# A change to a kernel

A Trainium2 kernel in raw Bass. Each change is traced through the code before it is run; then its result is given, and at the end why.

## The inputs

The reference program's inputs, by name, type and shape:

~~~text
r_bottom_output: float32 [2048, 128]
ids: int32 [2048, 26]
tbl_0: float32 [1250, 128]
tbl_1: float32 [12500, 128]
tbl_2: float32 [1250, 128]
tbl_3: float32 [12500, 128]
tbl_4: float32 [125000, 128]
tbl_5: float32 [1250, 128]
tbl_6: float32 [1000, 128]
tbl_7: float32 [1250, 128]
tbl_8: float32 [12500, 128]
tbl_9: float32 [1250, 128]
tbl_10: float32 [12500, 128]
tbl_11: float32 [12500, 128]
tbl_12: float32 [1250, 128]
tbl_13: float32 [12500, 128]
tbl_14: float32 [1000, 128]
tbl_15: float32 [12500, 128]
tbl_16: float32 [12500, 128]
tbl_17: float32 [1000, 128]
tbl_18: float32 [1250, 128]
tbl_19: float32 [1250, 128]
tbl_20: float32 [1000, 128]
tbl_21: float32 [1000, 128]
tbl_22: float32 [1250, 128]
tbl_23: float32 [1250, 128]
tbl_24: float32 [1250, 128]
tbl_25: float32 [1250, 128]
W_top1: float32 [479, 512]
b_top1: float32 [512]
W_top2: float32 [512, 256]
b_top2: float32 [256]
W_top3: float32 [256, 1]
~~~

## The kernel

This version passes the check below. Lines that stand in the diff are not repeated here, as marked.

~~~python
import concourse.bass as bass
from concourse import mybir
from contextlib import ExitStack
P = 128
BATCH = 2048
TILES = BATCH // P
D = 128
TABLES = 26
SLOTS = TABLES + 1
PAD = 32
GRP = P // 4
NG = SLOTS - 1
N1, N2 = 512, 256
C1 = N1 // P
PAIRS = SLOTS * (SLOTS - 1) // 2
HALF = SLOTS // 2
CHUNKS = [min(P, PAIRS - P * c) for c in range(-(-PAIRS // P))]
ROUND = 4
GROUPS_PER_STEP = 8
GRAM_STEPS = GRP // GROUPS_PER_STEP
ROWS = 3 * PAD + SLOTS
PAIR = 2 * P
PARTS = 3
def pair_row(f, g):
    return f * SLOTS - f * (f + 1) // 2 + g - f - 1
def w1_pieces():
    runs = [(NG * (HALF - r) - HALF + r, NG - r, pair_row(r, r + 1)) for r in range(HALF + 1)]
    runs += [(NG * (HALF - r) - HALF, r, pair_row(NG - r, NG - r + 1)) for r in range(1, HALF)]
    pieces = []
    for at, count, row in runs:
        while count:
            inside = min(count, P - at % P)
            pieces.append((at // P, at % P, inside, row))
            at, count, row = at + inside, count - inside, row + inside
    return pieces
def rounds_of(slots):
    runs = []
    for k in slots:
        if runs and runs[-1][-1] == k - 1 and len(runs[-1]) < ROUND:
            runs[-1].append(k)
        else:
            runs.append([k])
    rounds = []
    for run in runs:
        if rounds and sum(map(len, rounds[-1])) + len(run) <= ROUND:
            rounds[-1].append(run)
        else:
            rounds.append([run])
    return rounds
def build(nc, bottom, ids, tables, w1, b1, w2, b2, w3, out):
    fp32, bf16, fp16, i16 = mybir.dt.float32, mybir.dt.bfloat16, mybir.dt.float16, mybir.dt.int16
    ALU = mybir.AluOpType
    ACT = mybir.ActivationFunctionType
    hot_rows = min(tbl.shape[0] for tbl in tables)
    hot = [f for f in range(TABLES) if tables[f].shape[0] == hot_rows]
    HOT = len(hot)
    HC = -(-hot_rows // P)
    HP = hot_rows // HC
    assert HC * HP == hot_rows and hot_rows <= 2048
    hot_slots = rounds_of([1 + f for f in hot])
    rounds = rounds_of([k for k in range(SLOTS) if k - 1 not in hot])
    ROUNDS = len(rounds)
    COLUMNS = SLOTS - HOT
# ... lines 64 to 69 stand in the diff
        def sb(name, shape, dt=fp32):
            return ctx.enter_context(nc.sbuf_tensor(name, shape, dt))
        def ps(name, shape, dt=fp32):
            return ctx.enter_context(nc.psum_tensor(name, shape, dt))
        def sem(name):
            return ctx.enter_context(nc.semaphore(name))
        ident = sb("ident", [P, P])
        ident_bf = sb("ident_bf", [P, P], bf16)
        ident_fp16 = sb("ident_fp16", [P, P], fp16)
        ids_all = sb("ids_all", [P, TILES, TABLES], mybir.dt.int32)
        ids_hot = sb("ids_hot", [P, HOT, TILES], fp16)
        ids_wide = sb("ids_wide", [P, HOT, BATCH], fp16)
# ... lines 82 to 88 stand in the diff
        X = [sb(f"X{s}", [P, COLUMNS, D]) for s in range(2)]
        XT = [sb(f"XT{s}", [P, P, PAD]) for s in range(2)]
        gram_sb = sb("gram_sb", [P, NG, GRP])
        Z = sb("Z", [P, NG, PAD])
        folded = sb("folded", [P, HALF + 1, NG])
        fill_mask = sb("fill_mask", [P, HALF - 1, HALF - 1])
        ZT = sb("ZT", [P, len(CHUNKS), P])
        bottomT = [sb(f"bottomT{s}", [P, P]) for s in range(2)]
        XT16 = [x[:].rearrange("d p f -> d (p f)").bitcast(i16).rearrange("d (p c) -> d p c", p=P) for x in XT]
        w1_sb = sb("w1_sb", [P, len(CHUNKS) + 1, N1])
        w2_sb = sb("w2_sb", [P, C1, N2])
# ... lines 100 to 106 stand in the diff
        ysum = sb("ysum", [P, 1])
        y = sb("y", [P, TILES])
# ... lines 109 to 116 stand in the diff
        mask_ones = sem("mask_ones")
        mask_ready = sem("mask_ready")
        folded_high = sem("folded_high")
        folded_all = sem("folded_all")
        bottomt_moved = sem("bottomt_moved")
        ident_zero = sem("ident_zero")
        ident_ready = sem("ident_ready")
        pads_zero = sem("pads_zero")
        w1_in = sem("w1_in")
        w2_in = sem("w2_in")
        vecs_in = sem("vecs_in")
        xt_full = [sem(f"xt_full{k}") for k in range(2)]
        xt_moved = [sem(f"xt_moved{k}") for k in range(2)]
        gram_full = sem("gram_full")
        gram_dve = sem("gram_dve")
        gram_act = sem("gram_act")
        z_ready = sem("z_ready")
        zt_full = sem("zt_full")
# ... lines 135 to 142 stand in the diff
        y_ready = sem("y_ready")
        y_out = sem("y_out")
        all_ids_in = sem("all_ids_in")
        ids_hot_ready = sem("ids_hot_ready")
        idents_cast = sem("idents_cast")
        rows_counted = sem("rows_counted")
        rows_wide = sem("rows_wide")
        tab_in = [sem(f"tab_in{u}") for u in range(HOT)]
        tab_cast = [sem(f"tab_cast{k}") for k in range(2)]
        tab_rest = sem("tab_rest")
        tab_last = sem("tab_last")
        wide_full = sem("wide_full")
        wide_moved = sem("wide_moved")
        onehot_ready = sem("onehot_ready")
        hot_full = sem("hot_full")
        hot_moved = sem("hot_moved")
        hot_steps = sem("hot_steps")
        hot_placed = sem("hot_placed")
        load_steps = sem("load_steps")
        gather_steps = sem("gather_steps")
        fold_steps = sem("fold_steps")
        block = ctx.enter_context(nc.Block())
        def slots_of(r):
            return [k for run in rounds[r] for k in run]
        def tables_of(r):
            return [k - 1 for k in slots_of(r) if k > 0]
        moves = [sum(len(rounds[r]) for r in range(k, ROUNDS, 2)) for k in range(2)]
        hot_moves, u0 = [], 0
        for rnd in hot_slots:
            for run in rnd:
                hot_moves.append((u0, run))
                u0 += len(run)
        def moves_before(r):
            return sum(len(rounds[q]) for q in range(r % 2, r, 2))
        def wait(eng, s, value):
            if not (isinstance(value, int) and value <= 0):
                eng.wait_ge(s, value)
        def pipeline(eng, step):
            last = TILES // 2 - 1
            step(0, 0, 0, False, True)
            step(1, 0, 1, True, True)
            with eng.Fori(1, last) as n:
                step(2 * n, n, 0, True, True)
                step(2 * n + 1, n, 1, True, True)
# ... lines 187 to 195 stand in the diff
        def _(sp):
            def load_tile(t, s):
                wait(sp, xt_full[1], per_bank[1] * (t - 1))
                sp.sem_inc(load_steps, 1)
                sp.dma_start(idx[s][:], ids_v[:, t, :]).then_inc(ids_in[s], 16)
                sp.dma_start(X[s][:, 0, :], bottom_v[:, t, :]).then_inc(bottom_in[s], 16)
            load_tile(0, 0)
            sp.dma_start(ids_all[:], ids_v).then_inc(all_ids_in, 16)
            for u, f in enumerate(hot):
                sp.dma_start(tab[u], tables[f].rearrange("(p c) d -> p (c d)", p=HP)).then_inc(tab_in[u], 16)
            load_tile(1, 1)
# ... lines 207 to 214 stand in the diff
                load_tile(2 * n, 0)
                load_tile(2 * n + 1, 1)
            sp.wait_ge(y_ready, TILES)
            sp.dma_start(out.rearrange("(p t) o -> p (t o)", t=TILES), y[:]).then_inc(y_out, 16)
            sp.wait_ge(y_out, 16)
        w1_loads = 1 + len(w1_pieces())
        @block.gpsimd
        def _(pool):
            def gather(t, n, s):
                pool.wait_ge(ids_in[s], 16 * (n + 1))
                wait(pool, xt_full[1], per_bank[1] * (t - 1))
                pool.sem_inc(gather_steps, 1)
                for r in range(ROUNDS):
                    for f in tables_of(r):
                        column = first_column[r] + slots_of(r).index(1 + f)
                        pool.indirect_dma_start(X[s][:, column, :], None, tables[f],
                                                bass.IndirectOffsetOnAxis(idx[s][:, f:f + 1], 0)
                                                ).then_inc(gathered[s][r], 16)
            pool.memset(ident[:], 0.0).then_inc(ident_zero, 1)
            pool.wait_ge(ident_zero, 1)
            pool.affine_select(out=ident[:], in_=ident[:], compare_op=ALU.not_equal, fill=1.0, base=0,
                               pattern=[[-1, P]], channel_multiplier=1).then_inc(ident_ready, 1)
            pool.memset(fill_mask[:], 1.0).then_inc(mask_ones, 1)
            pool.wait_ge(mask_ones, 1)
            pool.affine_select(out=fill_mask[:], in_=fill_mask[:], compare_op=ALU.is_ge, fill=0.0,
                               base=HALF - 2, pattern=[[-1, HALF - 1], [-1, HALF - 1]], channel_multiplier=0).then_inc(mask_ready, 1)
            pool.iota(row_number[:], pattern=[[1, HC]], base=0, channel_multiplier=HC,
                      allow_small_or_imprecise_dtypes=True).then_inc(rows_counted, 1)
            gather(0, 0, 0)
            gather(1, 0, 1)
            with pool.Fori(1, TILES // 2) as n:
                gather(2 * n, n, 0)
                gather(2 * n + 1, n, 1)
        @block.tensor
        def _(pe):
            def spread_ids(k_from, k_to):
                for k in range(k_from, k_to):
                    u, four = k % HOT, k // HOT
                    wait(pe, wide_moved, k - 3)
                    for j in range(4):
                        t = 4 * four + j
                        mm = pe.matmul(spread_banks[k % 4][:, P * j:P * (j + 1)],
                                       ids_hot[:, u, t:t + 1].to_broadcast([P, P]), ident_fp16[:],
                                       start=True, stop=True)
                    mm.then_inc(wide_full, 1)
            def lookup(m, u, part_from, part_to):
                if part_from == 0:
                    pe.wait_ge(onehot_ready, HOT * m + u + 1)
                    wait(pe, hot_moved, HOT * m + u)
# ... lines 264 to 270 stand in the diff
                half = PARTS * HC // 2
                lookup(m, j // 2, half * (j % 2), half * (j % 2 + 1))
            def transposes(t, n, s, r):
                k = r % 2
                if r == 0:
                    pe.wait_ge(bottom_in[s], 16 * (n + 1))
                pe.wait_ge(gathered[s][r], 16 * len(tables_of(r)) * (n + 1))
                wait(pe, xt_moved[k], moves[k] * t + moves_before(r))
                for j in range(len(slots_of(r))):
                    halves = X[s][:, first_column[r] + j, :].bitcast(bf16).rearrange("p (d h) -> p h d", h=2)
                    for h in range(2):
                        mm = pe.transpose(xt_ps[k][:, 2 * j + h, :], halves[:, h, :], ident_bf[:])
                mm.then_inc(xt_full[k], 1)
            def gram(t, s, r):
                if r == 0:
# ... lines 286 to 351 stand in the diff
                gram(t, s, 2)
# ... lines 353 to 358 stand in the diff
            pe.wait_ge(pads_zero, 3)
            spread_ids(0, HOT)
            for u in range(HOT):
                pe.wait_ge(tab_cast[0], u + 1)
# ... lines 363 to 380 stand in the diff
                dst = XT16[s][:, :, 2 * run[0]:2 * (run[0] + m)].rearrange("d (grp q) c -> d c q grp", q=4)
# ... lines 382 to 402 stand in the diff
                dve.wait_ge(z_ready, t + 1)
                wait(dve, zt_full, t)
                dve.tensor_copy(folded[:], Z[:, :, HALF::-1].rearrange("p g f -> p f g")).then_inc(folded_high, 1)
                dve.wait_ge(folded_high, t + 1)
                dve.sem_inc(fold_steps, 1)
                first = PAD * (HALF - 1) + HALF + 1 + PAD + 1
                low = Z[:].rearrange("p g f -> p (g f)")[:, first:first + (PAD + 1) * (HALF - 1)]
                dve.copy_predicated(folded[:, 1:HALF, 0:HALF - 1], fill_mask[:].bitcast(mybir.dt.int32),
                                    low.rearrange("p (r c) -> p r c", c=PAD + 1)[:, :, 0:HALF - 1]
# ... lines 412 to 434 stand in the diff
                                         accum_out=ysum[:]).then_inc(prod_done, 1)
                dve.wait_ge(prod_done, t + 1)
                dve.tensor_copy(y[:, bass.ds(t, 1)], ysum[:]).then_inc(y_ready, 1)
# ... lines 438 to 459 stand in the diff
            dve.memset(t_ps[:], 0.0).then_inc(pads_zero, 1)
# ... lines 461 to 472 stand in the diff
                dve.tensor_tensor(tab[u], tab[u], tab_parts[:, u, 0, :], ALU.subtract).then_inc(tab_rest, 1)
            after_part0(0)
            for u in range(HOT):
                if u + 1 < HOT:
                    after_part0(u + 1)
# ... lines 478 to 486 stand in the diff
        @block.scalar
        def _(act):
# ... lines 489 to 542 stand in the diff
                act.wait_ge(tab_in[u], 16)
                act.copy(tab_parts[:, u, 0, :], tab[u]).then_inc(tab_cast[0], 1)
            def keep_spread(k):
                act.wait_ge(wide_full, k + 1)
                u, four = k % HOT, k // HOT
                act.copy(ids_wide[:, u, 4 * P * four:4 * P * (four + 1)], spread_banks[k % 4]
                         ).then_inc(wide_moved, 1)
            part0(0)
            part0(1)
            keep_spread(0)
            for u in range(HOT):
                act.wait_ge(tab_rest, u + 1)
                act.copy(tab_parts[:, u, 1, :], tab[u]).then_inc(tab_cast[1], 1)
                if u + 2 < HOT:
                    part0(u + 2)
                if u + 1 < HOT:
# ... lines 559 to 570 stand in the diff
    import numpy as _np
    import concourse.bacc as _bacc
    from concourse import mybir as _mybir
    from concourse.bass_utils import run_bass_kernel_spmd as _run
    nc = _bacc.Bacc("TRN2", target_bir_lowering=False, num_devices=1)
    arrays, dram = {}, {}
    for name in _INS:
        a = _np.ascontiguousarray(inputs[name])
        arrays[f"in_{name}_dram"] = a
        dram[name] = nc.dram_tensor(f"in_{name}_dram", a.shape, _mybir.dt.from_np(a.dtype),
                                    kind="ExternalInput").ap()
    out = nc.dram_tensor("out_0_dram", (BATCH, 1), _mybir.dt.float32, kind="ExternalOutput").ap()
    build(nc, dram["r_bottom_output"], dram["ids"], [dram[f"tbl_{f}"] for f in range(TABLES)],
          dram["W_top1"], dram["b_top1"], dram["W_top2"], dram["b_top2"], dram["W_top3"], out)
    r = _run(nc, [arrays], core_ids=[0])
    return r.results[0]["out_0_dram"]
~~~

## The check

Each version is built for the chip and then run in the instruction-level simulator with its race detector on. The run must end, and the outputs must be finite and agree with the reference within bounds. A version can fail by a data race, a semaphore race, a deadlock, NaN or inf, wrong values, a read of memory that it has not written, or a refusal by the build. The simulator fills memory that was never written with NaN and refuses most reads of bytes that still belong to an earlier tile. The race detector takes semaphore waits and drains, with what follows from them, as order. Queue order serves between TensorE's matmuls and transposes, except in the row-tile case below; on another engine it does not order a compute instruction's write after an earlier compute instruction's read, whatever the distance. It also counts as data races, when nothing orders them, two engines on one PSUM bank and 32-partition quadrant, reads included; two matmuls from different row tiles of one tiling mode into one bank and quadrant; and two Pool instructions in which different Q7 cores both read or both write the same 16 partitions, the cores being counted from each operand's start partition. A wait on an engine's compute instruction covers its earlier compute instructions. Most reads of SBUF or PSUM bytes last written under another tensor's name are refused, padding included.

## Change 1, to the kernel above

~~~diff
--- before.py
+++ after.py
@@ -64,6 +64,8 @@
     per_bank = ((ROUNDS + 1) // 2, ROUNDS // 2)
     first_column = [sum(len(run) for rnd in rounds[:r] for run in rnd) for r in range(ROUNDS)]
     hot_buffer = [u % 2 if u < HOT - 1 or HOT % 2 == 0 else 2 for u in range(HOT)]
+    hot_buffers = max(hot_buffer) + 1
+    first_buffer = [u % hot_buffers for u in range(HOT)]
     bottom_v = bottom.rearrange("(p t) d -> p t d", t=TILES)
     ids_v = ids.rearrange("(p t) f -> p t f", t=TILES)
     with ExitStack() as ctx:
@@ -82,7 +84,7 @@
         row_number = sb("row_number", [P, HC], fp16)
         row_wide = sb("row_wide", [P, HC, PAIR], fp16)
         tab_parts = sb("tab_parts", [HP, HOT, PARTS, HC * D], bf16)
-        onehot = [sb(f"onehot{k}", [HP, HC, PAIR], bf16) for k in range(max(hot_buffer) + 1)]
+        onehot = [sb(f"onehot{k}", [HP, HC, PAIR], bf16) for k in range(hot_buffers)]
         hotT = sb("hotT", [P, HOT, BATCH])
         tab = [hotT[0:HP, u, BATCH - HC * D:BATCH] for u in range(HOT)]
         idx = [sb(f"idx{s}", [P, TABLES], mybir.dt.int32) for s in range(2)]
@@ -100,7 +102,6 @@
         b1_sb = sb("b1_sb", [P, C1])
         b2_sb = sb("b2_sb", [P, N2])
         w3_sb = sb("w3_sb", [P, N2])
-        h1 = sb("h1", [P, N1])
         h1T = sb("h1T", [P, C1, P])
         h2 = sb("h2", [P, N2])
         prod = sb("prod", [P, N2])
@@ -109,8 +110,9 @@
         xt_ps = [ps(f"xt_ps{k}", [P, 2 * ROUND, P], bf16) for k in range(2)]
         gram_ps = ps("gram_ps", [P, 2, 512])
         hot_ps = ps("hot_ps", [P, PAIR])
-        t_ps = ps("t_ps", [P, C1, P])
-        h_ps = ps("h_ps", [P, N1])
+        t_ps = ps("t_ps", [P, len(CHUNKS), P])
+        h1_ps = ps("h1_ps", [P, C1, P])
+        h2_ps = ps("h2_ps", [P, 512])
         ids_in = [sem(f"ids_in{s}") for s in range(2)]
         bottom_in = [sem(f"bottom_in{s}") for s in range(2)]
         gathered = [[sem(f"gathered{s}_{r}") for r in range(ROUNDS)] for s in range(2)]
@@ -135,8 +137,6 @@
         zt_moved = sem("zt_moved")
         h1_full = sem("h1_full")
         h1_moved = sem("h1_moved")
-        h1t_full = sem("h1t_full")
-        h1t_moved = sem("h1t_moved")
         h2_full = sem("h2_full")
         h2_moved = sem("h2_moved")
         prod_done = sem("prod_done")
@@ -187,9 +187,11 @@
             step(2 * last, last, 0, True, False)
             step(2 * last + 1, last, 1, True, False)
         SPREADS = HOT * TILES // 4
-        spread_banks = [gram_ps[:, 0, :], gram_ps[:, 1, :], t_ps[:].rearrange("p c n -> p (c n)"), h_ps[:]]
+        spread_banks = [gram_ps[:, 0, :], gram_ps[:, 1, :], h1_ps[:].rearrange("p c n -> p (c n)"), h2_ps[:]]
         def spreads(u):
             return HOT + u * (SPREADS - HOT) // HOT
+        def buffer_of(m, u):
+            return onehot[(first_buffer if isinstance(m, int) and m == 0 else hot_buffer)[u]]
         def late_lookup(t, s):
             return s == 0 and not (isinstance(t, int) and t == 0)
         @block.sync
@@ -207,8 +209,10 @@
             for c, row, count, w_row in w1_pieces():
                 sp.dma_start(w1_sb[row:row + count, c, :], w1[w_row:w_row + count, :]).then_inc(w1_in, 16)
             sp.dma_start(w1_sb[:, len(CHUNKS), :], w1[PAIRS:PAIRS + D, :]).then_inc(w1_in, 16)
-            sp.dma_start(w2_sb[:], w2.rearrange("(p c) n -> p c n", c=C1)).then_inc(w2_in, 16)
-            sp.dma_start(b1_sb[:], b1.rearrange("(p c) -> p c", c=C1)).then_inc(vecs_in, 16)
+            sp.dma_start(w2_sb[:], w2.rearrange("(c p) n -> p c n", c=C1)).then_inc(w2_in, 16)
+            for c in range(C1):
+                sp.dma_start(b1_sb[:, c:c + 1], b1[P * c:P * (c + 1)].rearrange("(p o) -> p o", o=1)
+                             ).then_inc(vecs_in, 16)
             sp.dma_start(b2_sb[:], b2.rearrange("(o n) -> o n", o=1).to_broadcast([P, N2])).then_inc(vecs_in, 16)
             sp.dma_start(w3_sb[:], w3.rearrange("n o -> o n").to_broadcast([P, N2])).then_inc(vecs_in, 16)
             with sp.Fori(1, TILES // 2) as n:
@@ -264,7 +268,7 @@
                 for k in range(part_from, part_to):
                     part, c = k // HC, k % HC
                     mm = pe.matmul(hot_ps[:], tab_parts[:, u, part, D * c:D * (c + 1)],
-                                   onehot[hot_buffer[u]][:, c, :], start=(k == 0), stop=(k == PARTS * HC - 1))
+                                   buffer_of(m, u)[:, c, :], start=(k == 0), stop=(k == PARTS * HC - 1))
                 if part_to == PARTS * HC:
                     mm.then_inc(hot_full, 1)
             def lookup_segment(m, j):
@@ -286,66 +290,71 @@
                     pe.wait_ge(xt_moved[0], moves[0] * (t + 1))
                     pe.wait_ge(xt_moved[1], moves[1] * (t + 1))
                     pe.wait_ge(hot_placed, len(hot_moves) * (t + 1))
-                wait(pe, gram_dve, GRAM_STEPS * t + r)
-                wait(pe, gram_act, GRAM_STEPS * t + r)
-                for k in range(GROUPS_PER_STEP):
-                    grp = GROUPS_PER_STEP * r + k
-                    four = XT[s][:, 4 * grp:4 * (grp + 1), :]
-                    mm = pe.matmul(gram_ps[0:ROWS, k // 4, (k % 4) * 4 * NG:(k % 4 + 1) * 4 * NG],
-                                   four.rearrange("d q f -> d (q f)")[:, 0:ROWS], four[:, :, 1:SLOTS],
-                                   start=True, stop=True)
-                mm.then_inc(gram_full, 1)
+                for b in range(2):
+                    half = 2 * GRAM_STEPS * t + 2 * r + b
+                    wait(pe, gram_dve, half - 1)
+                    wait(pe, gram_act, half - 1)
+                    for k in range(GROUPS_PER_STEP // 2):
+                        grp = GROUPS_PER_STEP * r + GROUPS_PER_STEP // 2 * b + k
+                        four = XT[s][:, 4 * grp:4 * (grp + 1), :]
+                        mm = pe.matmul(gram_ps[0:ROWS, b, k * 4 * NG:(k + 1) * 4 * NG],
+                                       four.rearrange("d q f -> d (q f)")[:, 0:ROWS], four[:, :, 1:SLOTS],
+                                       start=True, stop=True)
+                    mm.then_inc(gram_full, 1)
             def z_transposes(t):
                 pe.wait_ge(folded_all, t + 1)
                 pairs = folded[:].rearrange("p r c -> p (r c)")[:, HALF:HALF + PAIRS]
                 for c, k in enumerate(CHUNKS):
                     mm = pe.transpose(t_ps[0:k, c, :], pairs[:, P * c:P * c + k], ident[:])
                 mm.then_inc(zt_full, 1)
-            def layer1(t, s):
-                pe.wait_ge(w1_in, 16 * w1_loads)
-                pe.wait_ge(bottomt_moved, t + 1)
-                pe.wait_ge(zt_moved, t + 1)
-                wait(pe, h2_moved, t)
-                for c, k in enumerate(CHUNKS):
-                    pe.matmul(h_ps[:], ZT[0:k, c, :], w1_sb[0:k, c, :], start=(c == 0), stop=False)
-                pe.matmul(h_ps[:], bottomT[s][:], w1_sb[:, len(CHUNKS), :], start=False,
-                          stop=True).then_inc(h1_full, 1)
-            def h1_transposes(t):
-                pe.wait_ge(h1_moved, t + 1)
-                chunks = h1[:].rearrange("b (p c) -> b c p", c=C1)
-                for c in range(C1):
-                    mm = pe.transpose(t_ps[:, c, :], chunks[:, c, :], ident[:])
-                mm.then_inc(h1t_full, 1)
+            def layer1(t, s, c_from, c_to):
+                if c_from == 0:
+                    pe.wait_ge(w1_in, 16 * w1_loads)
+                    pe.wait_ge(bottomt_moved, t + 1)
+                    pe.wait_ge(zt_moved, t + 1)
+                    wait(pe, h1_moved, C1 * t)
+                for c in range(c_from, c_to):
+                    outputs = slice(P * c, P * (c + 1))
+                    for j, k in enumerate(CHUNKS):
+                        pe.matmul(h1_ps[:, c, :], w1_sb[0:k, j, outputs], ZT[0:k, j, :], start=(j == 0), stop=False)
+                    pe.matmul(h1_ps[:, c, :], w1_sb[:, len(CHUNKS), outputs], bottomT[s][:], start=False,
+                              stop=True).then_inc(h1_full, 1)
             def layer2(t):
                 pe.wait_ge(w2_in, 16)
-                pe.wait_ge(h1t_moved, C1 * (t + 1))
+                wait(pe, h2_moved, t)
                 for c in range(C1):
-                    mm = pe.matmul(h_ps[:, 0:N2], h1T[:, c, :], w2_sb[:, c, :], start=(c == 0), stop=(c == C1 - 1))
+                    pe.wait_ge(h1_moved, C1 * t + c + 1)
+                    mm = pe.matmul(h2_ps[:, 0:N2], h1T[:, c, :], w2_sb[:, c, :], start=(c == 0), stop=(c == C1 - 1))
                 mm.then_inc(h2_full, 1)
             def step(t, n, s, mlp, lookups):
                 segments = iter(range(4) if s == 0 else range(4, 2 * HOT - 1))
+                last = s == 1 and not lookups
                 def segment():
                     if lookups:
                         lookup_segment(n + 1, next(segments))
-                transposes(t, n, s, 0)
-                transposes(t, n, s, 1)
+                first = isinstance(t, int) and t == 0
+                if not first:
+                    transposes(t, n, s, 0)
+                    transposes(t, n, s, 1)
                 if late_lookup(t, s):
                     lookup_segment(n, 2 * HOT - 1)
                 if s == 1:
                     segment()
-                transposes(t, n, s, 2)
-                transposes(t, n, s, 3)
                 if mlp:
                     z_transposes(t - 1)
-                transposes(t, n, s, 4)
-                transposes(t, n, s, 5)
+                if not first:
+                    transposes(t, n, s, 2)
+                    transposes(t, n, s, 3)
                 if mlp:
-                    layer1(t - 1, 1 - s)
+                    layer1(t - 1, 1 - s, 0, C1 // 2)
+                if not first:
+                    transposes(t, n, s, 4)
+                    transposes(t, n, s, 5)
+                if mlp:
+                    layer1(t - 1, 1 - s, C1 // 2, C1)
                 segment()
-                if mlp:
-                    h1_transposes(t - 1)
                 gram(t, s, 0)
-                if mlp:
+                if mlp and not last:
                     layer2(t - 1)
                 gram(t, s, 1)
                 segment()
@@ -353,6 +362,8 @@
                 segment()
                 gram(t, s, 3)
                 segment()
+                if last:
+                    layer2(t - 1)
             assert ROUNDS == 6 and GRAM_STEPS == 4 and HOT == 5
             pe.wait_ge(idents_cast, 2)
             pe.wait_ge(ids_hot_ready, HOT)
@@ -363,18 +374,21 @@
                 pe.wait_ge(tab_cast[1], u + 1)
                 pe.wait_ge(tab_last, u + 1)
                 lookup(0, u, 0, PARTS * HC)
+                if u < HOT - 1:
+                    transposes(0, 0, 0, u)
                 spread_ids(spreads(u), spreads(u + 1))
+            transposes(0, 0, 0, 4)
+            transposes(0, 0, 0, 5)
             pe.wait_ge(ident_ready, 1)
             pe.wait_ge(wide_moved, SPREADS)
             pipeline(pe, step)
             z_transposes(TILES - 1)
-            layer1(TILES - 1, 1)
-            h1_transposes(TILES - 1)
+            layer1(TILES - 1, 1, 0, C1)
             layer2(TILES - 1)
         def move_xt(eng, copy, t, n, s, r):
             k = r % 2
             eng.wait_ge(xt_full[k], per_bank[k] * t + r // 2 + 1)
-            wait(eng, gram_full, GRAM_STEPS * (t - 1))
+            wait(eng, gram_full, 2 * GRAM_STEPS * (t - 1))
             j = 0
             for run in rounds[r]:
                 m = len(run)
@@ -382,21 +396,23 @@
                 src = xt_ps[k][:, 2 * j:2 * (j + m), :].bitcast(i16).rearrange("d c (q grp) -> d c q grp", q=4)
                 copy(dst, src).then_inc(xt_moved[k], 1)
                 j += m
-        def move_gram(eng, copy, t, r, quadrants, done):
-            eng.wait_ge(gram_full, GRAM_STEPS * t + r + 1)
-            wait(eng, z_ready, t)
-            for q in quadrants:
-                rows = slice(PAD * q, PAD * (q + 1))
-                src = gram_ps[rows, :, 0:16 * NG].rearrange("p b (m n) -> p b m n", n=4 * NG)
-                dst = gram_sb[rows, :, GROUPS_PER_STEP * r:GROUPS_PER_STEP * (r + 1)]
-                last = copy(dst.rearrange("p g (b m) -> p b m g", b=2), src[:, :, :, NG * q:NG * (q + 1)])
-            last.then_inc(done, 1)
+        def move_gram(eng, copy, t, r, quadrants, done, fine):
+            for first, banks in ((0, 1), (1, 1)) if fine else ((0, 2),):
+                eng.wait_ge(gram_full, 2 * GRAM_STEPS * t + 2 * r + first + banks)
+                wait(eng, z_ready, t)
+                for q in quadrants:
+                    rows = slice(PAD * q, PAD * (q + 1))
+                    src = gram_ps[rows, first:first + banks, 0:16 * NG].rearrange("p b (m n) -> p b m n", n=4 * NG)
+                    group = GROUPS_PER_STEP * r + GROUPS_PER_STEP // 2 * first
+                    dst = gram_sb[rows, :, group:group + GROUPS_PER_STEP // 2 * banks]
+                    last = copy(dst.rearrange("p g (b m) -> p b m g", b=banks), src[:, :, :, NG * q:NG * (q + 1)])
+                last.then_inc(done, banks)
         @block.vector
         def _(dve):
             copy = nc.vector.tensor_copy
             def z_blocks(t):
-                dve.wait_ge(gram_dve, GRAM_STEPS * (t + 1))
-                dve.wait_ge(gram_act, GRAM_STEPS * (t + 1))
+                dve.wait_ge(gram_dve, 2 * GRAM_STEPS * (t + 1))
+                dve.wait_ge(gram_act, 2 * GRAM_STEPS * (t + 1))
                 wait(dve, folded_all, t)
                 dve.transpose(Z[:].rearrange("p g f -> p (g f)"),
                               gram_sb[:].rearrange("p g r -> p (g r)")).then_inc(z_ready, 1)
@@ -412,23 +428,28 @@
                                     ).then_inc(folded_all, 1)
             def one_hot(m, u):
                 wait(dve, wide_moved, u + 1 if isinstance(m, int) and m == 0 else SPREADS)
-                before = [v for v in range(u) if hot_buffer[v] == hot_buffer[u]]
-                if before:
-                    dve.wait_ge(hot_full, HOT * m + before[-1] + 1)
+                if isinstance(m, int) and m == 0:
+                    wait(dve, hot_full, u + 1 - hot_buffers)
+                elif u == 0 and isinstance(m, int) and m == 1:
+                    dve.wait_ge(hot_full, HOT)
                 else:
-                    last = max(v for v in range(HOT) if hot_buffer[v] == hot_buffer[u])
-                    wait(dve, hot_full, HOT * (m - 1) + last + 1)
+                    before = [v for v in range(u) if hot_buffer[v] == hot_buffer[u]]
+                    if before:
+                        dve.wait_ge(hot_full, HOT * m + before[-1] + 1)
+                    else:
+                        last = max(v for v in range(HOT) if hot_buffer[v] == hot_buffer[u])
+                        wait(dve, hot_full, HOT * (m - 1) + last + 1)
                 ids_of = ids_wide[0:HP, u:u + 1, bass.ds(PAIR * m, PAIR)]
-                dve.tensor_tensor(onehot[hot_buffer[u]][:], ids_of.to_broadcast([HP, HC, PAIR]),
+                dve.tensor_tensor(buffer_of(m, u)[:], ids_of.to_broadcast([HP, HC, PAIR]),
                                   row_wide[0:HP], ALU.is_equal).then_inc(onehot_ready, 1)
             def move_zt(t):
                 dve.wait_ge(zt_full, t + 1)
-                wait(dve, h1_full, t)
-                dve.tensor_copy(ZT[:], t_ps[:, 0:len(CHUNKS), :]).then_inc(zt_moved, 1)
+                wait(dve, h1_full, C1 * t)
+                dve.tensor_copy(ZT[:], t_ps[:]).then_inc(zt_moved, 1)
             def layer3(t):
                 dve.wait_ge(h2_full, t + 1)
                 wait(dve, prod_done, t)
-                dve.tensor_tensor(h2[:], h_ps[:, 0:N2], b2_sb[:], ALU.add).then_inc(h2_moved, 1)
+                dve.tensor_tensor(h2[:], h2_ps[:, 0:N2], b2_sb[:], ALU.add).then_inc(h2_moved, 1)
                 dve.wait_ge(h2_moved, t + 1)
                 wait(dve, y_ready, t)
                 dve.scalar_tensor_tensor(prod[:], h2[:], 0.0, w3_sb[:], ALU.max, ALU.mult,
@@ -438,22 +459,23 @@
             def step(t, n, s, mlp, lookups):
                 if lookups and s == 0:
                     one_hot(n + 1, 0)
-                move_xt(dve, copy, t, n, s, 2)
                 if mlp:
                     move_zt(t - 1)
-                move_xt(dve, copy, t, n, s, 4)
+                if not (isinstance(t, int) and t == 0):
+                    move_xt(dve, copy, t, n, s, 2)
+                    move_xt(dve, copy, t, n, s, 4)
                 if lookups:
                     one_hot(n + 1, (1, 3)[s])
-                move_gram(dve, copy, t, 0, (0, 1), gram_dve)
+                move_gram(dve, copy, t, 0, (0, 1), gram_dve, not lookups)
                 if mlp:
                     layer3(t - 1)
-                move_gram(dve, copy, t, 1, (0, 1), gram_dve)
+                move_gram(dve, copy, t, 1, (0, 1), gram_dve, not lookups)
                 if lookups and s == 1:
                     one_hot(n + 1, 4)
-                move_gram(dve, copy, t, 2, (0, 1), gram_dve)
+                move_gram(dve, copy, t, 2, (0, 1), gram_dve, not lookups)
                 if lookups and s == 0:
                     one_hot(n + 1, 2)
-                move_gram(dve, copy, t, 3, (0, 1), gram_dve)
+                move_gram(dve, copy, t, 3, (0, 1), gram_dve, not lookups)
                 z_blocks(t)
             for s in range(2):
                 dve.memset(XT[s][:, :, SLOTS:PAD], 0.0).then_inc(pads_zero, 1)
@@ -461,12 +483,12 @@
             dve.wait_ge(ident_ready, 1)
             dve.tensor_copy(ident_fp16[:], ident[:]).then_inc(idents_cast, 1)
             dve.tensor_copy(ident_bf[:], ident[:]).then_inc(idents_cast, 1)
+            dve.wait_ge(rows_counted, 1)
+            dve.tensor_copy(row_wide[:], row_number[:].rearrange("p (c o) -> p c o", o=1
+                                                                 ).to_broadcast([P, HC, PAIR])).then_inc(rows_wide, 1)
             dve.wait_ge(all_ids_in, 16)
             for u, f in enumerate(hot):
                 dve.tensor_copy(ids_hot[:, u, :], ids_all[:, :, f]).then_inc(ids_hot_ready, 1)
-            dve.wait_ge(rows_counted, 1)
-            dve.tensor_copy(row_wide[:], row_number[:].rearrange("p (c o) -> p c o", o=1
-                                                                 ).to_broadcast([P, HC, PAIR])).then_inc(rows_wide, 1)
             dve.wait_ge(rows_wide, 1)
             def after_part0(u):
                 dve.wait_ge(tab_cast[0], u + 1)
@@ -478,9 +500,14 @@
                 dve.wait_ge(tab_cast[1], u + 1)
                 dve.tensor_tensor(tab_parts[:, u, 2, :], tab[u], tab_parts[:, u, 1, :],
                                   ALU.subtract).then_inc(tab_last, 1)
-                one_hot(0, u)
+                if u < 3:
+                    one_hot(0, u)
+            one_hot(0, 3)
+            move_xt(dve, copy, 0, 0, 0, 2)
+            one_hot(0, 4)
+            move_xt(dve, copy, 0, 0, 0, 4)
             dve.wait_ge(mask_ready, 1)
-            dve.wait_ge(vecs_in, 48)
+            dve.wait_ge(vecs_in, 16 * (C1 + 2))
             pipeline(dve, step)
             move_zt(TILES - 1)
             layer3(TILES - 1)
@@ -489,54 +516,54 @@
             copy = nc.scalar.copy
             def move_bottom(t, s):
                 act.wait_ge(xt_moved[0], moves[0] * t + 1)
-                wait(act, h1_full, t - 1)
+                wait(act, h1_full, C1 * (t - 1))
                 act.copy(bottomT[s][:].rearrange("d (q grp) -> d q grp", q=4),
                          XT[s][:, :, 0].rearrange("d (grp q) -> d q grp", q=4)).then_inc(bottomt_moved, 1)
-            def move_h1(t):
-                act.wait_ge(h1_full, t + 1)
-                wait(act, h1t_full, t)
-                act.copy(h1[:], h_ps[:]).then_inc(h1_moved, 1)
-            def relu_h1(t):
-                act.wait_ge(h1t_full, t + 1)
-                wait(act, h2_full, t)
-                for c in range(C1):
-                    act.activation(h1T[:, c, :], t_ps[:, c, :], ACT.Relu,
-                                   bias=b1_sb[:, c:c + 1]).then_inc(h1t_moved, 1)
+            def relu_h1(t, c_from, c_to):
+                for c in range(c_from, c_to):
+                    act.wait_ge(h1_full, C1 * t + c + 1)
+                    wait(act, h2_full, t)
+                    act.activation(h1T[:, c, :], h1_ps[:, c, :], ACT.Relu,
+                                   bias=b1_sb[:, c:c + 1]).then_inc(h1_moved, 1)
             def keep_hot(m, u):
                 act.wait_ge(hot_full, HOT * m + u + 1)
                 act.sem_inc(hot_steps, 1)
                 act.copy(hotT[:, u, bass.ds(PAIR * m, PAIR)], hot_ps[:]).then_inc(hot_moved, 1)
             def place_hot(t, n, s):
                 act.wait_ge(hot_moved, HOT * (n + 1))
-                wait(act, gram_full, GRAM_STEPS * (t - 1))
+                wait(act, gram_full, 2 * GRAM_STEPS * (t - 1))
                 act.sem_inc(hot_steps, 1)
                 for u0, run in hot_moves:
                     dst = XT[s][:, :, run[0]:run[0] + len(run)].rearrange("d (grp q) c -> d c q grp", q=4)
                     src = hotT[:, u0:u0 + len(run), bass.ds(P * t, P)].rearrange("d c (q grp) -> d c q grp", q=4)
                     act.copy(dst, src).then_inc(hot_placed, 1)
             def step(t, n, s, mlp, lookups):
-                move_xt(act, copy, t, n, s, 0)
-                move_xt(act, copy, t, n, s, 1)
+                first = isinstance(t, int) and t == 0
+                if not first:
+                    move_xt(act, copy, t, n, s, 0)
+                    move_xt(act, copy, t, n, s, 1)
                 if late_lookup(t, s):
                     keep_hot(n, HOT - 1)
-                move_xt(act, copy, t, n, s, 3)
+                if not first:
+                    move_xt(act, copy, t, n, s, 3)
                 place_hot(t, n, s)
-                move_xt(act, copy, t, n, s, 5)
+                if mlp:
+                    relu_h1(t - 1, 0, C1 // 2)
+                if not first:
+                    move_xt(act, copy, t, n, s, 5)
                 move_bottom(t, s)
                 if mlp:
-                    move_h1(t - 1)
+                    relu_h1(t - 1, C1 // 2, C1)
                 if lookups and s == 1:
                     keep_hot(n + 1, 2)
-                if mlp:
-                    relu_h1(t - 1)
-                move_gram(act, copy, t, 0, (2, 3), gram_act)
-                move_gram(act, copy, t, 1, (2, 3), gram_act)
+                move_gram(act, copy, t, 0, (2, 3), gram_act, not lookups)
+                move_gram(act, copy, t, 1, (2, 3), gram_act, not lookups)
                 if lookups and s == 0:
                     keep_hot(n + 1, 0)
-                move_gram(act, copy, t, 2, (2, 3), gram_act)
+                move_gram(act, copy, t, 2, (2, 3), gram_act, not lookups)
                 if lookups and s == 1:
                     keep_hot(n + 1, 3)
-                move_gram(act, copy, t, 3, (2, 3), gram_act)
+                move_gram(act, copy, t, 3, (2, 3), gram_act, not lookups)
                 if lookups and s == 0:
                     keep_hot(n + 1, 1)
             def part0(u):
@@ -559,12 +586,14 @@
                     keep_spread(u + 1)
             for u in range(HOT):
                 keep_hot(0, u)
+                if u in (0, 1, 3):
+                    move_xt(act, copy, 0, 0, 0, u)
                 for k in range(spreads(u), spreads(u + 1)):
                     keep_spread(k)
-            act.wait_ge(vecs_in, 48)
+            move_xt(act, copy, 0, 0, 0, 5)
+            act.wait_ge(vecs_in, 16 * (C1 + 2))
             pipeline(act, step)
-            move_h1(TILES - 1)
-            relu_h1(TILES - 1)
+            relu_h1(TILES - 1, 0, C1)
 _INS = (["r_bottom_output", "ids"] + [f"tbl_{f}" for f in range(TABLES)]
         + ["W_top1", "b_top1", "W_top2", "b_top2", "W_top3"])
 def kernel(**inputs):
~~~

### Trace

1. The hunks in order.
- Setup: `hot_buffers` = 3 and `first_buffer` = [0,1,2,0,1], against `hot_buffer` = [0,1,0,1,2].
- SBUF: `h1` goes.
- PSUM: `t_ps` shrinks to 3 chunks. `h_ps` becomes `h1_ps` [P,4,128] and `h2_ps` [P,512].
- Semaphores: `h1t_full` and `h1t_moved` go.
- Spread banks now use `h1_ps` and `h2_ps`. `buffer_of` is new.
- SP: `w2` is loaded as "(c p)", and `b1` in four column DMAs.
- PE: lookup uses `buffer_of`. Gram runs by half with two increments per step. `layer1` produces transposed output chunks. `layer2` waits per chunk, and in the last step it moves to the end. Tile 0's transposes move to the prelude.
- `move_xt`: its gram count doubles. `move_gram`: a fine mode per bank.
- DVE: one-hot waits, `move_zt`, `layer3` from `h2_ps`, step order, and prelude.
- ACT: `move_h1` goes, `relu_h1` reads `h1_ps` by chunk, and prelude moves are added.

2. PSUM space. `PAIRS` = 351, so `CHUNKS` = [128,128,95]. Banks are 1+1 for `xt_ps`, 2 for `gram_ps`, and 1 each for `hot_ps`, `t_ps` (1536 B), `h1_ps` (4·128·4 = 2048 B) and `h2_ps`. The sum is 8, exactly full. The old `hot_ps` (1 KiB) was followed by 2 KiB tensors, and `h_ps[:]` took whole-bank matmuls, so the placement already kept to banks.

3. Does `dve.tensor_copy(ZT[:], t_ps[:])` read unwritten rows 95..127 of chunk 2? `dve.memset(t_ps[:], 0.0)` fills them and no transpose reaches them. The rows hold zeros.

4. Prelude one-hots. For m = 0, `wait(dve, hot_full, u + 1 - hot_buffers)` gives u=3: 1 and u=4: 2, which free buffers 0 and 1 after lookups 0 and 1. For m = 1, u = 0 waits for 5, so all of m = 0 has finished before any reuse. These waits cover the changed buffer map.

5. Can the prelude lock? PE does lookup u, then `transposes(0, 0, 0, u)` for u = 0..3. ACT moves rounds 0, 1 and 3 after `keep_hot(0, u)`. DVE issues one_hot 3 (needs `hot_full` 1) before moving round 2, and PE issues transposes 2 after lookup 2. Lookup 3 needs `onehot_ready` 4, which precedes that move. One_hot 4 needs `hot_full` 2. Rounds 4 and 5 follow. No cycle there.

6. Gram counts. `half = 8t + 2r + b`, with a wait for `half - 1`. For t=0, r=1, b=0 the wait is 1; coarse mode jumps by 2, so bank 0 is free. For b=1 the wait is 2, also met. In fine mode half 3 needs 2 moves, which is bank 1 of round 0. Each tile adds 8 either way: 4·2 or 8·1. PE on one bank beside a reader on the other is legal.

7. New layout of `layer1`: `w1_sb[0:k, j, outputs]` is the stationary operand, K = k, M = 128; `ZT[0:k, j, :]` moves with N = 128. The output has hidden units on partitions. `w2` in "(c p)" order and `b1_sb[:, c]` = b1[128c..] agree with it. `vecs_in` is 16·(4+2) = 96, matching six DMAs.

8. What separates ACT's reads of `h1_ps` from PE's writes? All four chunks are 512 B each in one 2 KiB bank, on all quadrants. PE: `for c in range(c_from, c_to)`, each chunk ending in `stop=True).then_inc(h1_full, 1)`, with no wait between chunks. The guard in `layer1`, `wait(pe, h1_moved, C1 * t)`, stands at `c_from == 0` and covers the previous tile. ACT: `act.wait_ge(h1_full, C1 * t + c + 1)`, then `act.activation(h1T[:, c, :], h1_ps[:, c, :], ...)`.

9. By hand in PE step 1, `layer1(0, 0, 0, 2)`: chunk 0 ends and `h1_full` = 1. ACT, past `place_hot(1)`, may start reading columns 0..127. PE goes straight on to chunk 1, columns 128..255 of that bank. ACT's read of chunk 0 does not wait for chunk 1 (that would be 2), and chunk 1 does not wait for the read (`h1_moved` 1). Neither direction is ordered.

10. Could disjoint columns excuse it? The Trainium skill's PSUM page says two engines on the same bank and quadrant collide at a different address as well, and that the guard must be by bank and quadrant. The check counts the same. The removed design had `h1_full` once per tile before `move_h1`, and `h1t_full` after all four transposes before `relu_h1`; those whole-bank waits went with the diff. The race stands, and repeats in the second half: chunk 3 against the read of chunk 2.

11. `layer2` in the last step. PE with t=15, s=1, `lookups` False has `last` True, so `layer2(14)` follows gram 3. DVE still runs `layer3(t - 1)` between `move_gram` 0 and 1, waiting for `h2_full` 15. Steps 1..14 supply 14.

12. Follow the counts at t=15: after `move_gram` 0, `gram_dve` = 120 + 2 = 122. PE gram 1 waits for 121 and 122, and passes. Gram 2, b=0: half = 124, wait for 123. DVE cannot reach `move_gram` 1 before `h2_full` 15, and PE cannot reach `layer2(14)` before `gram_dve` 123. That is a certain deadlock, but only in the sixteenth tile.

13. Remaining reuse. `z_transposes(t)` overwrites `t_ps` after PE has waited for `zt_moved` in the preceding `layer1`. `move_zt` waits for `h1_full` 4t before replacing `ZT`. `h1T` is guarded by `wait(act, h2_full, t)`, and `h2_ps` by `h2_moved`. These hold.

14. Ranking. Two faults follow from printed lines. The `h1_ps` bank conflict is unordered already in tile 0's MLP, during step 1, whatever the schedule. The `layer3`/`layer2` cycle is certain too, but is met only in step 15. A race detector working from semaphore order should report the first before the run reaches the second. The forecast is a data race on the `h1_ps` bank; deadlock is the alternative should the bank conflict go unreported.

Verdict before the run: it fails with a data race (chance of passing: 2 in 100).

### Result

The version failed with a data race.

~~~text
PsumBankConflict: PSUM bank conflict (core 0): Activation READ(h1_ps) and the earlier PE WRITE(h1_ps) both use PSUM bank 6, partitions 0-31, and nothing orders them: the earlier instruction is PE instruction #375 and engine Activation is only synchronized with PE instructions through #371.
Prior Instruction I-902 :  PE Matmult out=[dt.float32@h1_ps_set+128:[[512, 128], [1, 128]]] in=[dt.float32@bottomT0_set:[[128, 128], [1, 128]], dt.float32@w1_sb_set+1664:[[2048, 128], [1, 128]]] start_tensor_calc=False stop_tensor_calc=True tile_size=(128, 128) tile_position=(0, 0)  update:S[h1_full]++1
Current Instruction I-2490 : ACT Activation wait:S[h1_full]>=1 out=[dt.float32@h1T_set:[[512, 128], [1, 128]]] in=[dt.float32@h1_ps_set:[[512, 128], [1, 128]], dt.float32@b1_sb_set:[[4, 128], [1, 1]], 1, 0] func=ActivationFunctionType.Relu  update:S[h1_moved]++1
~~~

## Trying a fix

Steps 8 and 9 found this: ACT's `h1_full` >= 1 covers PE only through #371, while #375 is chunk 1's last matmul (`h1_ps` + 128). Write and read must alternate by whole bank; waiting per half keeps both `layer1` halves. Step 12's `layer2`/`layer3` cycle is mended too.

~~~diff
--- before.py
+++ after.py
@@ -315,4 +315,6 @@
                     wait(pe, h1_moved, C1 * t)
                 for c in range(c_from, c_to):
+                    if c == C1 // 2:
+                        pe.wait_ge(h1_moved, C1 * t + C1 // 2)
                     outputs = slice(P * c, P * (c + 1))
                     for j, k in enumerate(CHUNKS):
@@ -468,5 +470,6 @@
                     one_hot(n + 1, (1, 3)[s])
                 move_gram(dve, copy, t, 0, (0, 1), gram_dve, not lookups)
-                if mlp:
+                last = s == 1 and not lookups
+                if mlp and not last:
                     layer3(t - 1)
                 move_gram(dve, copy, t, 1, (0, 1), gram_dve, not lookups)
@@ -478,4 +481,6 @@
                 move_gram(dve, copy, t, 3, (0, 1), gram_dve, not lookups)
                 z_blocks(t)
+                if last:
+                    layer3(t - 1)
             for s in range(2):
                 dve.memset(XT[s][:, :, SLOTS:PAD], 0.0).then_inc(pads_zero, 1)
@@ -522,5 +527,5 @@
             def relu_h1(t, c_from, c_to):
                 for c in range(c_from, c_to):
-                    act.wait_ge(h1_full, C1 * t + c + 1)
+                    act.wait_ge(h1_full, C1 * t + C1 // 2 * (c // (C1 // 2) + 1))
                     wait(act, h2_full, t)
                     act.activation(h1T[:, c, :], h1_ps[:, c, :], ACT.Relu,
~~~

ACT now reads chunks 0 and 1 only after `h1_full` reaches 4t+2, and PE writes chunk 2 only after `h1_moved` reaches 4t+2; the second half waits for 4t+4. The new wait on ACT closes no cycle, because rounds 0, 1 and 3 and `place_hot` need only earlier PE work. In tile 15 DVE finishes all gram moves before `layer3(14)`. The main risk is a hidden fault in the rearranged prelude or the fine gram moves. Chance of passing: 77 in 100.

The patched version passed the check.

The pass bears out the repair of the `h1_ps` race; it was not run on a chip. It cures the fault: writes and reads of the one bank now alternate, two chunks at a time, and chunk 0 is no longer read during chunk 1's write. `relu_h1` could instead wait for all four chunks, with PE's new wait left out; with both, PE and ACT would wait for each other. `place_hot` also waits for ACT's own `hot_moved`, not "only earlier PE work". No run tested the `layer3` hunks alone; PE's `layer2` could move back instead.

## Why change 1 failed

The deciding rule, one bank and 32-partition quadrant, is in the message and the skill's PSUM page. The page reports an error and wrong reads on trn2, so on a chip the run could end with that error and wrong values if the accesses overlap.

In the passing kernel one `h1_full` increment followed the whole `h_ps` write, and `relu_h1` waited for `h1t_full` after all four transposes.

The trace in hindsight. The forecast was right: steps 8 to 10 decided it. The result confirms step 2's placement: counting banks in allocation order puts `h1_ps` in bank 6. No run reached the deadlock of steps 11 and 12. Recounted, it holds: `gram_dve` stops at 120 + 2 = 122, gram 2 needs 123, and `h2_full` stops at 14 while `layer3(14)` needs 15. The patched version does not have it, because DVE defers `layer3(t - 1)` past `z_blocks(t)` when `last`.

To carry over. When a change splits one PSUM result into chunks signalled separately, check every chunk written in that bank and quadrant, not just the chunk read: each write must be ordered before the read, by the reader's wait, or after it, by a wait of the PE.
